# A change to a kernel

A Trainium2 kernel in raw Bass. Each change is traced through the code before it is run; then its result is given, and at the end why.

## The inputs

The reference program's inputs, by name, type and shape:

~~~text
x: float32 [2, 512, 128]
ctx_768: float32 [2, 32, 96]
mask_BxS_bf0: bool [2, 512]
mask_BxS2_bf0: bool [2, 32]
L0_xattn_ln1_w: float32 [128]
L0_xattn_ln1_b: float32 [128]
L0_xattn_qkv_w: float32 [128, 384]
L0_xattn_qkv_b: float32 [384]
L0_xattn_proj_w: float32 [128, 128]
L0_xattn_proj_b: float32 [128]
L0_xattn_ln2_w: float32 [128]
L0_xattn_ln2_b: float32 [128]
L0_xattn_q_w: float32 [128, 128]
L0_xattn_q_b: float32 [128]
L0_xattn_k_w: float32 [96, 128]
L0_xattn_k_b: float32 [128]
L0_xattn_v_w: float32 [96, 128]
L0_xattn_v_b: float32 [128]
L0_xattn_out_w: float32 [128, 128]
L0_xattn_out_b: float32 [128]
L0_xattn_ln3_w: float32 [128]
L0_xattn_ln3_b: float32 [128]
L0_xattn_mlp1_w: float32 [128, 512]
L0_xattn_mlp1_b: float32 [512]
L0_xattn_mlp2_w: float32 [512, 128]
L0_xattn_mlp2_b: float32 [128]
L1_xattn_Wq1: float32 [128, 1024]
L1_xattn_Wk1: float32 [128, 1024]
L1_xattn_Wv1: float32 [128, 1024]
L1_xattn_Wo1: float32 [1024, 128]
L1_xattn_bo1: float32 [128]
L1_xattn_Wq2: float32 [128, 1024]
L1_xattn_Wk2: float32 [96, 1024]
L1_xattn_Wv2: float32 [96, 1024]
L1_xattn_Wo2: float32 [1024, 128]
L1_xattn_bo2: float32 [128]
L1_xattn_Wp: float32 [128, 1024]
L1_xattn_bp: float32 [1024]
L1_xattn_W2: float32 [512, 128]
L1_xattn_b2: float32 [128]
L1_xattn_g1: float32 [128]
L1_xattn_be1: float32 [128]
L1_xattn_g2: float32 [128]
L1_xattn_be2: float32 [128]
L1_xattn_g3: float32 [128]
L1_xattn_be3: float32 [128]
L2_xattn_wq1: float32 [1024, 128]
L2_xattn_wk1: float32 [1024, 128]
L2_xattn_wv1: float32 [1024, 128]
L2_xattn_wo1: float32 [128, 1024]
L2_xattn_bo1: float32 [128]
L2_xattn_wq2: float32 [1024, 128]
L2_xattn_wk2: float32 [1024, 96]
L2_xattn_wv2: float32 [1024, 96]
L2_xattn_wo2: float32 [128, 1024]
L2_xattn_bo2: float32 [128]
L2_xattn_w_geglu: float32 [1024, 128]
L2_xattn_b_geglu: float32 [1024]
L2_xattn_w_ffout: float32 [128, 512]
L2_xattn_b_ffout: float32 [128]
L2_xattn_ln1_g: float32 [128]
L2_xattn_ln1_b: float32 [128]
L2_xattn_ln2_g: float32 [128]
L2_xattn_ln2_b: float32 [128]
L2_xattn_ln3_g: float32 [128]
L2_xattn_ln3_b: float32 [128]
L3_xattn_n1_w: float32 [128]
L3_xattn_n1_b: float32 [128]
L3_xattn_n2_w: float32 [128]
L3_xattn_n2_b: float32 [128]
L3_xattn_n3_w: float32 [128]
L3_xattn_n3_b: float32 [128]
L3_xattn_q1_w: float32 [128, 1024]
L3_xattn_k1_w: float32 [128, 1024]
L3_xattn_v1_w: float32 [128, 1024]
L3_xattn_o1_w: float32 [1024, 128]
L3_xattn_o1_b: float32 [128]
L3_xattn_q2_w: float32 [128, 1024]
L3_xattn_k2_w: float32 [96, 1024]
L3_xattn_v2_w: float32 [96, 1024]
L3_xattn_o2_w: float32 [1024, 128]
L3_xattn_o2_b: float32 [128]
L3_xattn_ff1_w: float32 [128, 1024]
L3_xattn_ff1_b: float32 [1024]
L3_xattn_ff2_w: float32 [512, 128]
L3_xattn_ff2_b: float32 [128]
~~~

## The kernel

This version passes the check below. Parts that the changes do not touch are left out, as marked.

~~~python
import concourse.bass as bass
from concourse import mybir
from contextlib import ExitStack
B, T, C = 2, 512, 128
NT = B * T // 128
TB = T // 128
S, CE = 32, 96
H = 16
D0 = C // H
D = 64
HID = 512
FC = HID // 128
G0 = 4
NG = H // G0
TURNS = H // 2
LOOP_LAYERS = 3
ROW_MASK, ROW_MAX = 3 * D0, 3 * D0 + 1
BIG = 1e30
class Steps:
    def __init__(self, engine, semaphore):
        self.engine, self.semaphore, self.base, self.n = engine, semaphore, 0, 0
    def add(self, instruction):
        instruction.then_inc(self.semaphore, 1)
        self.n += 1
    def wait(self):
        self.engine.wait_ge(self.semaphore, self.base + self.n)
    def enter(self, index, per_turn):
        kept = (self.base, self.n, per_turn)
        self.base, self.n = self.base + self.n + index * per_turn, 0
        return kept
    def leave(self, kept, turns):
        base, n, per_turn = kept
        assert self.n == per_turn, (self.n, per_turn)
        self.base, self.n = base, n + turns * per_turn
def decoder_stack_kernel(nc, x_in, ctx_t, tgt_mask, enc_mask, consts, w0_qk, w0, wk0, vec0, rows0,
                         w_attn, w_ctx, w_cross, w_ff, vec, rows, out):
    f32, f32r, bf16, u8 = mybir.dt.float32, mybir.dt.float32r, mybir.dt.bfloat16, mybir.dt.uint8
    ALU = mybir.AluOpType
    ACT = mybir.ActivationFunctionType
    X = mybir.AxisListType.X
    EPS = 1e-5
    SCALE0 = float(D0) ** -0.5
    SCALE = float(D) ** -0.5
# ... lines 44 to 46 left out
    with ctx:
        def sb(name, shape, dt=f32):
            return ctx.enter_context(nc.sbuf_tensor(name, shape, dt))
        def sem(name):
            return ctx.enter_context(nc.semaphore(name))
        x = sb("x", [128, NT, C])
        xhat = sb("xhat", [128, NT, C])
        hT = sb("hT", [128, NT * 128])
# ... lines 55 to 62 left out
        ident, tri = cst[:, 0:128], cst[:, 128:256]
        sQ, tQ, sK, tK = (cst[:, 256 + n:257 + n] for n in range(4))
        head_mask = cst[:, 260:260 + H]
        ident_bf = sb("ident_bf", [128, 128], bf16)
        tri_bf = sb("tri_bf", [128, 128], bf16)
        ones_row = sb("ones_row", [1, 128])
        ctxT = sb("ctxT", [CE, B * S])
        wqk = sb("wqk", [128, 2 * 128 + 2])
# ... lines 71 to 85 left out
        QX = sb("QX", [128, 4, T], f32r)
        KX = sb("KX", [128, 4, T], f32r)
        KB = sb("KB", [128, 4, T], f32r)
        QB = sb("QB", [128, 4, T], f32r)
        V = sb("V", [128, B, TB, C])
# ... lines 91 to 110 left out
        OS = V[:, 0, :, :].rearrange("p t c -> p (t c)")
        QH, KH, QX0 = QX[:, 0, :], QX[:, 1, :], QX[:, 2, :]
        KX0, QM = KX[:, 0:2, :], KX[:, 2:4, :]
        Qt = sb("Qt", [128, T])
        Kt = sb("Kt", [128, T])
        mcol0 = sb("mcol0", [128, TB, 128])
        room = sb("room", [128, 2 * G0 * TB * T])
# ... lines 118 to 134 left out
        tmr = sb("tmr", [1, B, T], bf16)
        onehot = sb("onehot", [1, 128], bf16)
        km8 = sb("km8", [128, NT], u8)
        keep = sb("keep", [128, NT])
        ps = ctx.enter_context(nc.psum_tensor("ps", [128, 8, 512], f32))
        consts_loaded, x_loaded, masks_loaded = sem("consts_loaded"), sem("x_loaded"), sem("masks_loaded")
        w0_loaded, wqk_loaded = sem("w0_loaded"), sem("wqk_loaded")
# ... lines 142 to 151 left out
        q0_ready, q0_hi, q0_done = sem("q0_ready"), sem("q0_hi"), sem("q0_done")
        k0_ready, k0_hi, k0_done = sem("k0_ready"), sem("k0_hi"), sem("k0_done")
        d0_ready, d0_max = sem("d0_ready"), sem("d0_max")
        m0_ready, m0_done = sem("m0_ready"), sem("m0_done")
        s0_ready, s0_exp, s0_masked = sem("s0_ready"), sem("s0_exp"), sem("s0_masked")
        vg_done, o0_ready, o0_copied = sem("vg_done"), sem("o0_ready"), sem("o0_copied")
# ... lines 158 to 175 left out
        ATTN, CROSS, FF = range(3)
        UNITS = H * B
        UNITS0 = NG * B
        LAST = TURNS - 1
        def half_nth(L, part, b):
            return (L * 3 + part) * B + b + 1
        def nth(l, i, k, per, e):
            return (l * UNITS + i * 4 + k) * per + e + 1
        def qk_nth(l, i, k, per=1, e=0):
            return nth(l, i, k, per, e) + 2 * per
        def couple_nth(l, i, b):
            return (l * TURNS + i) * B + b + 1
        def pairs_nth(l, i):
            return (l * TURNS + i) * 2 + 2
        def of_pair(i, n):
            if isinstance(i, int):
                return wa[:, i, n * C:(n + 1) * C]
            return wa[:, bass.ds(i, 1), n * C:(n + 1) * C].rearrange("p a n -> p (a n)")
        def score_bank(n):
            return (0, 1, 6, 7)[n % 4]
        def rows_of(b):
            return slice(b * TB, (b + 1) * TB)
        def cols_of(b):
            return slice(b * T, (b + 1) * T)
        @block.sync
        def _(sp):
# ... lines 202 to 206 left out
            sp.dma_start(r0[:, :, :], rows0.partition_broadcast(128)).then_inc(w0_loaded, 16)
            sp.dma_start(wqk[:, :], w0_qk[0, :, :]).then_inc(wqk_loaded, 16)
            def layer_loads(l, first):
                layer = bass.ds(l, 1)
# ... lines 211 to 216 left out
                if first:
                    sp.wait_ge(o0_ready, UNITS0)
                else:
                    sp.wait_ge(op_ready, l * TURNS * B)
# ... lines 221 to 228 left out
            with sp.Fori(1, NG) as g:
                sp.wait_ge(k0_done, g * B)
                sp.dma_start(wqk[:, :], w0_qk[bass.ds(g, 1), :, :].rearrange("a p n -> (a p) n"))\
                  .then_inc(wqk_loaded, 16)
            layer_loads(0, True)
            with sp.Fori(1, LOOP_LAYERS) as l:
# ... lines 235 to 240 left out
        def _(pool):
# ... lines 242 to 249 left out
            pool.memset(QB[:, :, :].bitcast(f32), 0.0).then_inc(zeroed, 1)
            pool.memset(onehot[:, :], 0.0).then_inc(zeroed, 1)
            pool.memset(pick[:, :, :], 0.0).then_inc(zeroed, 1)
            pool.wait_ge(zeroed, 5)
            pool.memset(mcol0[:, :, :], 0.0).then_inc(setup_done, 1)
            pool.memset(Vg[:, :, :, :, :], 0.0).then_inc(setup_done, 1)
            pool.memset(KB[:, :, :].bitcast(f32), 1.0).then_inc(setup_done, 1)
# ... lines 257 to 262 left out
            def inverse_std(L, part, halves=range(B)):
                for b in halves:
                    pool.wait_ge(ln_var, half_nth(L, part, b))
                    steps.add(pool.tensor_tensor(veps[:, rows_of(b)], mv[:, rows_of(b), 1], eps[:, rows_of(b)],
                                                 ALU.add))
                    steps.wait()
                    pool.tensor_tensor(rstd[:, rows_of(b)], veps[:, rows_of(b)], mhalf[:, rows_of(b)], ALU.pow)\
                        .then_inc(ln_rstd, 1)
            def add_bias(L, part, row):
                for b in range(B):
                    pool.wait_ge(ln_xhat, half_nth(L, part, b))
                    pool.tensor_tensor(x[:, rows_of(b), :], x[:, rows_of(b), :],
                                       row.unsqueeze(1).to_broadcast([128, TB, C]), ALU.add).then_inc(bias_added, 1)
            def normalise_cross(L):
                for n in range(NT):
                    pool.wait_ge(c_rec, L * NT + n + 1)
                    p = Pc[:, n % 2, :].rearrange("p (h s) -> p h s", s=S)
                    pool.tensor_tensor(p, p, crec[:, n % 2, :].unsqueeze(2).to_broadcast([128, H, S]),
                                       ALU.mult).then_inc(c_norm, 1)
                    if n == NT - 2:
                        inverse_std(L, FF, (0,))
                inverse_std(L, FF, (1,))
            def zero_diagonal(u, b):
                for t in range(TB):
                    pool.wait_ge(s0_exp, (u * TB + t) * 2 + 2)
                    pool.wait_ge(pad_written, u * TB + t + 1)
                    pool.tensor_tensor(pool_pad[:, :], mhalf[:, 0:1], mhalf[:, 0:1], ALU.add)\
                        .then_inc(pad_written, 1)
                    blk = P0[:, b, :, t * T + t * 128:t * T + (t + 1) * 128]
                    pool.affine_select(out=blk, in_=blk, compare_op=ALU.is_ge, fill=0.0, base=0,
                                       pattern=[[0, G0], [1, 128]], channel_multiplier=-1).then_inc(s0_masked, 1)
            inverse_std(0, ATTN)
            pool.wait_ge(w0_loaded, 64)
# ... lines 296 to 327 left out
        def _(act):
            for b in range(B):
                act.dma_start(x[:, rows_of(b), :], x_dram[:, rows_of(b), :]).then_inc(x_loaded, 16)
            def finish_ln(L, part, scale, bias, l=None, halves=range(B)):
                for b in halves:
                    act.wait_ge(ln_turned, half_nth(L, part, b))
                    act.activation(hT[:, cols_of(b)], ps[:, 6 + b, :], ACT.Identity, bias=bias, scale=scale)\
                       .then_inc(ln_hT, 1)
                    if l is not None:
                        act.activation(hTh[:, cols_of(b)], ps[:, 6 + b, :], ACT.Identity, bias=bias, scale=scale)\
                           .then_inc(ln_hi, 1)
            def turn_out(L, n):
                act.wait_ge(ct_ready, L * NT + n + 1)
                if n >= 2:
                    act.wait_ge(co_ready, L * NT + n - 1)
                act.activation(P2T[:, n % 2, :, :].rearrange("p j t -> p (j t)"), ps[:, 2 + n % 2, :],
                               ACT.Copy).then_inc(ct_done, 1)
            def cross_act(L, scale, ff_scale, ff_bias):
                for n in range(NT):
                    act.wait_ge(c_sub, L * NT + n + 1)
                    if n >= 2:
                        act.wait_ge(ct_ready, L * NT + n - 1)
                    act.activation(Pc[:, n % 2, :], Ec[:, n % 2, :], ACT.Exp, scale=scale).then_inc(c_exp, 1)
                    if n >= 1:
                        turn_out(L, n - 1)
                turn_out(L, NT - 1)
                finish_ln(L, FF, ff_scale, ff_bias, halves=(0,))
            act.wait_ge(consts_loaded, 32)
            act.wait_ge(kv2_ready, 1)
            act.activation(K2T[:, :], ps[:, 4, 0:B * S], ACT.Identity, bias=v0[:, 10:11]).then_inc(kv2_done, 1)
            act.activation(V2T[:, :], ps[:, 4, B * S:2 * B * S], ACT.Identity, bias=v0[:, 11:12])\
               .then_inc(kv2_done, 1)
            finish_ln(0, ATTN, v0[:, 0:1], v0[:, 1:2])
            for b in range(B):
                act.wait_ge(g_ready, b + 1)
                act.activation(Gm[:, b, :], ps[:, b, :], ACT.Copy).then_inc(g_done, 1)
            for b in range(B):
                act.wait_ge(u_ready, b + 1)
                act.activation(Um[:, b, :, :].rearrange("p j c -> p (j c)"), ps[:, 4 + b, :], ACT.Copy)\
                   .then_inc(u_done, 1)
            def q_hi(u):
                act.wait_ge(q0_ready, u + 1)
                act.activation(QH[:, :], ps[:, 6, :], ACT.Identity, bias=wqk[:, 256:257]).then_inc(q0_hi, 1)
            def k_hi(u):
                act.wait_ge(k0_ready, u + 1)
                act.activation(KH[:, :], ps[:, 6, :], ACT.Identity, bias=wqk[:, 257:258]).then_inc(k0_hi, 1)
            def exps0(u, b, t):
                for j2 in range(2):
                    act.wait_ge(s0_ready, (u * TB + t) * 2 + j2 + 1)
                    act.activation(P0[:, b, 2 * j2:2 * j2 + 2, t * T + t * 128:(t + 1) * T],
                                   ps[:, 2 + 2 * j2:4 + 2 * j2, 0:T - t * 128], ACT.Exp, scale=SCALE0)\
                       .then_inc(s0_exp, 1)
            def sums_out(u):
                act.wait_ge(o0_ready, u + 1)
                act.activation(OS, ps[:, 7, :], ACT.Copy).then_inc(o0_copied, 1)
            def unit0_act(u, b, first=False, last=False):
                if not last:
                    q_hi(u + 1)
                exps0(u, b, 0)
                if not last:
                    k_hi(u + 1)
                for t in range(1, TB):
                    exps0(u, b, t)
                if not first:
                    sums_out(u - 1)
            q_hi(0)
            k_hi(0)
            unit0_act(0, 0, first=True)
            unit0_act(1, 1)
            with act.Fori(1, NG - 1) as g:
                for b in range(B):
                    unit0_act(g * B + b, b)
            for b in range(B):
                unit0_act(UNITS0 - B + b, b, last=b == B - 1)
            sums_out(UNITS0 - 1)
            for b in range(B):
                act.wait_ge(ot0_ready, b + 1)
                act.activation(OT0[:, cols_of(b)], ps[:, b, :], ACT.Copy).then_inc(ot0_done, 1)
            finish_ln(0, CROSS, v0[:, 2:3], v0[:, 3:4])
            cross_act(0, SCALE0, v0[:, 4:5], v0[:, 5:6])
            for b in range(B):
                for j in range(FC):
# ... lines 410 to 412 left out
                    act.wait_ge(f_ready, n + 1)
                    act.activation(uT[:, b, j, :], ps[:, 2 * (n % 2), :], ACT.Gelu, bias=v0[:, 6 + j:7 + j])\
                       .then_inc(f_gelu, 1)
            act.wait_ge(setup_done, 12)
            with act.Fori(0, LOOP_LAYERS) as l:
                def weights_hi(i, n):
                    act.activation(Wh[:, n, :], of_pair(i, n), ACT.Copy).then_inc(w_hi, 1)
# ... lines 420 to 422 left out
                for n, dst in enumerate((K2b, V2b)):
                    act.wait_ge(kv2_ready, 1 + l * 2 + n + 1)
                    for e in range(2):
                        half = slice(64 * e, 64 * e + 64)
                        ins = act.activation(
                            dst[half, :, :, e * S:(e + 1) * S].rearrange("p j b s -> p (j b) s"),
# ... lines 429 to 443 left out
                def halves(e):
                    return slice(64 * e, 64 * e + 64), slice(64 - 64 * e, 128 - 64 * e)
                def q_hi_parts(i, k, slot):
                    act.wait_ge(qk_ready, qk_nth(l, i, k))
                    for e in range(2):
                        own = halves(e)[0]
                        act.activation(QX[own, slot + e, :], ps[own, 6, :], ACT.Copy)
                        act.activation(QB[own, slot + e, :], ps[own, 6, :], ACT.Copy).then_inc(qk_hi, 1)
                def k_hi_parts(i, k, slot):
                    act.wait_ge(qk_ready, qk_nth(l, i, k))
                    for e in range(2):
                        own, other = halves(e)
                        act.activation(KX[own, slot + e, :], ps[own, 6, :], ACT.Copy)
                        act.activation(KX[other, slot + e, :], ps[own, 6, :], ACT.Copy).then_inc(qk_hi, 1)
                def v_out(i, b):
                    act.wait_ge(v_ready, couple_nth(l, i, b))
                    act.activation(V[:, b, :, :].rearrange("p t c -> p (t c)"), ps[:, 6, :], ACT.Copy)\
                       .then_inc(v_done, 1)
                def exps(i, k, e):
                    act.wait_ge(s_ready, nth(l, i, k, 2, e))
                    act.activation(Pt[:, k, 2 * e:2 * e + 2, :], ps[:, 2 * e:2 * e + 2, :], ACT.Exp,
                                   scale=SCALE).then_inc(s_exp, 1)
                def sums_out(i, b):
                    act.wait_ge(o_ready, couple_nth(l, i, b))
                    act.activation(Os, ps[:, 7, :], ACT.Copy).then_inc(o_copied, 1)
                def unit(i, k, first=False):
                    more = not (i is LAST and k >= 2)
                    if k == 3:
# ... lines 472 to 508 left out
        def _(dve):
            steps = Steps(dve, dve_step)
            def ln_stats(L, part, b, x_ready, x_nth):
                dve.wait_ge(x_ready, x_nth)
                for n in range(b * TB, (b + 1) * TB):
                    ins = dve.bn_stats(stats[:, n, :], x[:, n, :])
                steps.add(ins)
                steps.wait()
                dve.memset(dve_pad[:, :], 0.0)
                for n in range(b * TB, (b + 1) * TB):
                    ins = dve.bn_aggr(mv[:, n, :], stats[:, n, :])
                ins.then_inc(ln_var, 1)
            def ln_normalise(L, part, b):
                dve.wait_ge(ln_rstd, half_nth(L, part, b))
                for n in range(b * TB, (b + 1) * TB):
                    ins = dve.tensor_scalar(xhat[:, n, :], x[:, n, :], mv[:, n, 0:1], rstd[:, n:n + 1],
                                            ALU.subtract, ALU.mult)
                ins.then_inc(ln_xhat, 1)
            def layer_norm(L, part, x_ready, x_nth):
                for b in range(B):
                    ln_stats(L, part, b, x_ready, x_nth(b))
                for b in range(B):
                    ln_normalise(L, part, b)
            def cross_dve(L):
                def softmax(n):
                    dve.wait_ge(c_ready, L * NT + n + 1)
                    sc = ps[:, score_bank(n), :].rearrange("p (h s) -> p h s", s=S)
                    steps.add(dve.tensor_reduce(cmax[:, n % 2, :], sc, X, ALU.max))
                    steps.wait()
                    if n >= 2:
                        dve.wait_ge(c_exp, L * NT + n - 1)
                    dve.tensor_tensor(Ec[:, n % 2, :].rearrange("p (h s) -> p h s", s=S), sc,
                                      cmax[:, n % 2, :].unsqueeze(2).to_broadcast([128, H, S]),
                                      ALU.subtract).then_inc(c_sub, 1)
                def sums(n):
                    dve.wait_ge(c_exp, L * NT + n + 1)
                    steps.add(dve.tensor_reduce(csum[:, n % 2, :],
                                                Pc[:, n % 2, :].rearrange("p (h s) -> p h s", s=S), X, ALU.add))
                    steps.wait()
                    if n >= 2:
                        dve.wait_ge(c_norm, L * NT + n - 1)
                    dve.reciprocal(crec[:, n % 2, :], csum[:, n % 2, :]).then_inc(c_rec, 1)
                def add_out(n):
                    dve.wait_ge(bias_added, half_nth(L, CROSS, n // TB))
                    dve.wait_ge(co_ready, L * NT + n + 1)
                    dve.tensor_tensor(x[:, n, :], ps[:, 4 + n % 2, 0:C], x[:, n, :], ALU.add).then_inc(c_added, 1)
# ... lines 555 to 569 left out
            def ff_out(L):
                for b in range(B):
                    dve.wait_ge(bias_added, half_nth(L, FF, b))
                    dve.wait_ge(fo_ready, L * B + b + 1)
                    dve.tensor_tensor(x[:, rows_of(b), :], ps[:, 4 + b, :].rearrange("p (t c) -> p t c", c=C),
                                      x[:, rows_of(b), :], ALU.add).then_inc(ff_added, 1)
                    ln_stats(L + 1, ATTN, b, ff_added, L * B + b + 1)
            dve.wait_ge(consts_loaded, 32)
            dve.tensor_copy(ident_bf[:, :], ident).then_inc(bf_done, 1)
            dve.tensor_copy(tri_bf[:, :], tri).then_inc(bf_done, 1)
            layer_norm(0, ATTN, x_loaded, lambda b: 32)
            dve.wait_ge(zeroed, 5)
            for t in range(TB):
                dve.memset(pick[32 * t:32 * t + 1, t, :], 1.0).then_inc(setup_done, 1)
            dve.wait_ge(masks_loaded, 48)
            dve.tensor_scalar(tmr[:, :, :], tm8[:, :, :], -BIG, None, ALU.mult).then_inc(masks_done, 1)
            steps.add(dve.tensor_scalar(keep[:, :], km8[:, :], -1.0, 1.0, ALU.mult, ALU.add))
            steps.add(dve.tensor_scalar(em[:, :, :], em8[:, :, :], -BIG, None, ALU.mult))
            steps.add(dve.tensor_scalar(keepn[:, :, :], em8[:, :, :], -1.0, 1.0, ALU.mult, ALU.add))
            steps.wait()
            steps.add(dve.tensor_reduce(poison[:, 0:B], keepn[:, :, :], X, ALU.add))
            steps.wait()
            steps.add(dve.reciprocal(poison[:, B:2 * B], poison[:, 0:B]))
            steps.wait()
            steps.add(dve.tensor_scalar(poison[:, 2 * B:3 * B], poison[:, B:2 * B], 0.0, None, ALU.mult))
            dve.wait_ge(kv2_done, 2)
            for b in range(B):
                for src, dst in ((K2T, Ec), (V2T, Pc)):
                    ins = dve.tensor_tensor(dst[:, b, :].rearrange("p (h s) -> p h s", s=S),
                                            src[:, b * S:(b + 1) * S].unsqueeze(1).to_broadcast([128, H, S]),
                                            head_mask.unsqueeze(2).to_broadcast([128, H, S]), ALU.mult)
                ins.then_inc(blocks_done, 1)
            dve.wait_ge(w0_loaded, 64)
            for b in range(B):
# ... lines 604 to 610 left out
                for t in range(TB):
                    n = b * TB + t
                    dve.tensor_scalar(Vaug[:, n, :, 0:D0], Vaug[:, n, :, 0:D0], keep[:, n:n + 1], None, ALU.mult)
                    ins = dve.tensor_copy(Vaug[:, n, :, D0], keep[:, n:n + 1].to_broadcast([128, H]))
                ins.then_inc(v0_done, 1)
            for b in range(B):
                dve.wait_ge(qb_ready, b + 1)
                steps.add(dve.tensor_tensor(cross_bias[:, b, :].rearrange("p (h s) -> p h s", s=S),
                                            ps[0:1, 6 + b, :].rearrange("p (h s) -> p h s", s=S),
                                            em[:, b, :].unsqueeze(1).to_broadcast([1, H, S]), ALU.add))
                steps.wait()
                dve.tensor_scalar(cross_bias[:, b, :], cross_bias[:, b, :], poison[:, 2 * B + b:2 * B + b + 1], None,
                                  ALU.add).then_inc(cross_bias_done, 1)
            def q_part(u):
                dve.wait_ge(q0_hi, u + 1)
                steps.add(dve.tensor_scalar(Qt[:, :], ps[:, 6, :], wqk[:, 256:257], tQ, ALU.add, ALU.mult))
                steps.wait()
                dve.scalar_tensor_tensor(out=QX0[:, :], in0=QH[:, :].bitcast(f32), scalar=sQ, in1=Qt[:, :],
                                         op0=ALU.mult, op1=ALU.add).then_inc(q0_done, 1)
            def k_part(u, parity):
                dve.wait_ge(k0_hi, u + 1)
                steps.add(dve.tensor_scalar(Kt[:, :], ps[:, 6, :], wqk[:, 257:258], tK, ALU.add, ALU.mult))
                steps.wait()
                dve.scalar_tensor_tensor(out=KX0[:, parity, :], in0=KH[:, :].bitcast(f32), scalar=sK, in1=Kt[:, :],
                                         op0=ALU.mult, op1=ALU.add).then_inc(k0_done, 1)
            mcol0_heads = mcol0[:, :, :].rearrange("p t (j r) -> p t j r", r=32)
            def maxima0(u):
                for t in range(TB):
                    for j in range(G0):
                        dve.wait_ge(d0_ready, (u * TB + t) * G0 + j + 1)
                        dve.tensor_reduce(mcol0_heads[:, t, j, ROW_MAX:ROW_MAX + 1], ps[:, j % 2, 0:(t + 1) * 128],
                                          X, ALU.max, negate=True).then_inc(d0_max, 1)
            def outputs0(u, heads, cols, b):
                dve.wait_ge(o0_turned, u + 1)
                o = ps[:, 7, :].rearrange("p (t j d) -> p t j d", j=G0, d=32)
                r = rden0[:, b, :].rearrange("p (t j) -> p t j", j=G0)
                steps.add(dve.reciprocal(r, o[:, :, :, D0]))
                steps.wait()
                for t in range(TB):
                    ins = dve.tensor_tensor(O0[:, b * TB + t, cols].rearrange("p (j d) -> p j d", d=D0),
                                            o[:, t, :, 0:D0], r[:, t, :].unsqueeze(2).to_broadcast([128, G0, D0]),
                                            ALU.mult)
                ins.then_inc(o0_done, 1)
            def values_of(u, g, b):
                if isinstance(u, int) and u < 2:
                    pass
                else:
                    dve.wait_ge(o0_ready, u - 1)
                for t in range(TB):
                    ins = dve.tensor_copy(Vg[:, b, t, :, 0:D0 + 1], Vaug[:, b * TB + t, heads_at(g), :])
                ins.then_inc(vg_done, 1)
            def heads_at(g):
                return bass.ds(g * G0, G0)
            def cols_at(g):
                return bass.ds(g * (G0 * D0), G0 * D0)
            def unit0(g, b, first=False, last=False, normalise=True):
                u = g * B + b
                dve.wait_ge(m0_ready, u + 1)
                dve.tensor_tensor(QM[:, b, :], ps[:, 6, :], QX0[:, :].bitcast(f32), ALU.add).then_inc(m0_done, 1)
                if normalise:
                    outputs0(u - 2, heads_at(g - 1), cols_at(g - 1), b)
                if not last:
                    dve.wait_ge(m0_done, u + 1)
                    q_part(u + 1)
                    k_part(u + 1, (b + 1) % 2)
                values_of(u, g, b)
                if not last:
                    maxima0(u + 1)
            dve.wait_ge(setup_done, 12)
            dve.wait_ge(wqk_loaded, 16)
            q_part(0)
            k_part(0, 0)
            maxima0(0)
            unit0(0, 0, first=True, normalise=False)
            unit0(0, 1, normalise=False)
            with dve.Fori(1, NG - 1) as g:
# ... lines 687 to 702 left out
            with dve.Fori(0, LOOP_LAYERS) as l:
                kept_l = steps.enter(l, 3 * B + 2 * NT)
                def weights_lo(i, n):
                    dve.wait_ge(w_hi, pairs_nth(l, i) - 1 + n)
                    dve.tensor_tensor(Wl[:, n, :], of_pair(i, n), Wh[:, n, :].bitcast(f32),
                                      ALU.subtract).then_inc(w_lo, 1)
# ... lines 709 to 717 left out
                def lo_parts(i, k, slot):
                    dve.wait_ge(qk_hi, qk_nth(l, i, k, 2, 1))
                    for e in range(2):
                        own, other = slice(64 * e, 64 * e + 64), slice(64 - 64 * e, 128 - 64 * e)
                        if k % 2 == 0:
                            ins = dve.tensor_tensor(QX[other, slot + e, :], ps[own, 6, :],
                                                    QX[own, slot + e, :].bitcast(f32), ALU.subtract)
                        else:
                            ins = dve.tensor_tensor(KB[own, slot + e, :], ps[own, 6, :],
                                                    KX[own, slot + e, :].bitcast(f32), ALU.subtract)
                    ins.then_inc(qk_lo, 1)
                def maximum(i, k, t):
                    dve.wait_ge(d_ready, nth(l, i, k, TB, t))
                    dve.tensor_reduce(mcol[:, t:t + 1], ps[:, 4 + t % 2, :], X, ALU.max, negate=True)\
                       .then_inc(d_max, 1)
                def inverse_sums(i, b):
                    dve.wait_ge(l_ready, couple_nth(l, i, b))
                    dve.reciprocal(Lr, ps[:, 5, 0:2 * 128]).then_inc(l_rec, 1)
                def normalise(i, b):
                    dve.wait_ge(o_copied, couple_nth(l, i, b))
                    dve.wait_ge(l_spread, couple_nth(l, i, b))
                    dve.tensor_tensor(On, ps[:, 7, :], Os, ALU.mult).then_inc(o_norm, 1)
                def add_output(i, b):
                    dve.wait_ge(op_ready, couple_nth(l, i, b))
                    dve.tensor_tensor(x[:, rows_of(b), :], ps[:, 7, :].rearrange("p (t c) -> p t c", c=C),
                                      x[:, rows_of(b), :], ALU.add).then_inc(o_done, 1)
                def unit(i, k, first=False, last=False):
                    e = k % 2
                    before = (i, 0) if k >= 2 else None if first else (i - 1, 1)
# ... lines 747 to 791 left out
                for b in range(B):
                    for j in range(FC):
                        n = b * FC + j
                        dve.wait_ge(f_gelu, (l + 1) * B * FC + n + 1)
                        dve.scalar_tensor_tensor(out=uT[:, b, j, :], in0=ps[:, 2 * (n % 2) + 1, :],
                                                 scalar=vl[:, 6 + j:7 + j], in1=gl[:, n % 2, :],
                                                 op0=ALU.add, op1=ALU.mult).then_inc(f_u, 1)
                ff_out(l + 1)
                steps.leave(kept_l, LOOP_LAYERS)
        @block.tensor
        def _(pe):
            def turn_ln(L, part, halves=range(B)):
                for b in halves:
                    pe.wait_ge(ln_xhat, half_nth(L, part, b))
                    for t in range(TB):
                        mm = pe.transpose(ps[:, 6 + b, t * 128:(t + 1) * 128], xhat[:, b * TB + t, :], ident)
                    mm.then_inc(ln_turned, 1)
# ... lines 809 to 822 left out
                def turn(n):
                    pe.wait_ge(c_norm, L * NT + n + 1)
                    if n >= 2:
                        pe.wait_ge(ct_done, L * NT + n - 1)
                    for j in range(4):
                        mm = pe.transpose(ps[:, 2 + n % 2, j * 128:(j + 1) * 128], Pc[:, n % 2, j * 128:(j + 1) * 128],
                                          ident)
                    mm.then_inc(ct_ready, 1)
                def outs(n):
                    pe.wait_ge(ct_done, L * NT + n + 1)
                    if n >= 2:
                        pe.wait_ge(c_added, L * NT + n - 1)
                    for j in range(4):
                        mm = pe.matmul(ps[:, 4 + n % 2, 0:C], P2T[:, n % 2, j, :], Um[:, n // TB, j, :],
                                       start=j == 0, stop=j == 3)
                    mm.then_inc(co_ready, 1)
# ... lines 839 to 851 left out
            def ff_pe(L, hidden, w_out, used):
                def outs(b):
                    pe.wait_ge(*used(b * FC + FC - 1))
                    for t in range(TB):
                        for j in range(FC):
                            mm = pe.matmul(ps[:, 4 + b, t * C:(t + 1) * C], uT[:, b, j, t * 128:(t + 1) * 128],
                                           w_out[:, j, :], start=j == 0, stop=j == FC - 1)
                    mm.then_inc(fo_ready, 1)
                def hid(n):
                    b, j = n // FC, n % FC
                    if j == 0:
                        pe.wait_ge(ln_hT, half_nth(L, FF, b))
                    if n >= 2:
                        pe.wait_ge(*used(n - 2))
                    for bank, w in hidden(n, j):
                        mm = pe.matmul(ps[:, bank, :], w, hT[:, cols_of(b)], start=True, stop=True)
                    mm.then_inc(f_ready, 1)
                for n in range(FC + 2):
# ... lines 870 to 882 left out
            for b in range(B):
                pe.wait_ge(ln_hT, b + 1)
                for t in range(TB):
                    n = b * TB + t
                    mm = pe.matmul(ps[:, 2 + b, t * C:(t + 1) * C], hT[:, n * 128:(n + 1) * 128], w0_v, start=True,
                                   stop=True)
                mm.then_inc(v0_ready, 1)
            for b in range(B):
                pe.wait_ge(blocks_done, b + 1)
                pe.matmul(ps[:, b, :], w0_qT, Ec[:, b, :], start=True, stop=True).then_inc(g_ready, 1)
                pe.matmul(ps[0:1, 6 + b, :], v0[:, 12:13], Ec[:, b, :], start=True, stop=True).then_inc(qb_ready, 1)
            for b in range(B):
                for j in range(4):
                    mm = pe.matmul(ps[:, 4 + b, j * C:(j + 1) * C], Pc[:, b, j * 128:(j + 1) * 128], w0_out,
                                   start=True, stop=True)
                mm.then_inc(u_ready, 1)
            def q_proj(u, b):
                pe.matmul(ps[:, 6, :], wqk[:, 0:128], hT[:, cols_of(b)], start=True, stop=True).then_inc(q0_ready, 1)
            def k_proj(u, b):
                pe.wait_ge(q0_done, u + 1)
                pe.matmul(ps[:, 6, :], wqk[:, 128:256], hT[:, cols_of(b)], start=True, stop=False)
                pe.matmul(ps[:, 6, :], onehot[:, :], tmr[:, b, :], start=False, stop=True).then_inc(k0_ready, 1)
            def row_max_scores(u, b, t, j, fresh):
                if t == 0 and j == 0:
                    pe.wait_ge(k0_done, u + 1)
                if not fresh:
                    pe.wait_ge(d0_max, (u * TB + t) * G0 + j - 1)
                w = (t + 1) * 128
                rows_j = slice(32 * j, 32 * j + 32)
                pe.matmul(ps[:, j % 2, 0:w], QX0[rows_j, t * 128:w], KX0[rows_j, b, 0:w], start=True, stop=False)
                pe.matmul(ps[:, j % 2, w - 128:w], ident_bf[:, :], tri_bf[:, :], start=False, stop=True)\
                  .then_inc(d0_ready, 1)
            def turned_scores(u, b, t, fresh):
                for j2 in range(2):
                    if not (fresh and t == 0):
                        pe.wait_ge(s0_exp, (u * TB + t) * 2 + j2 - 1)
                    for jj in range(2):
                        rows_j = slice(32 * (2 * j2 + jj), 32 * (2 * j2 + jj) + 32)
                        mm = pe.matmul(ps[:, 2 + 2 * j2 + jj, 0:T - t * 128], KX0[rows_j, b, t * 128:(t + 1) * 128],
                                       QM[rows_j, b, t * 128:T], start=True, stop=True)
                    mm.then_inc(s0_ready, 1)
            pieces0 = [(j, s) for j in range(G0) for s in range(TB)]
            def weighted0(b, pieces):
                for j, s in pieces:
                    mm = pe.matmul(ps[32 * j:32 * j + 32, 7, s * 128:T], Vg[:, b, s, j, :],
                                   P0[:, b, j, s * T + s * 128:(s + 1) * T], start=s == 0, stop=s == TB - 1)
                return mm
            def turn_sums(u):
                pe.wait_ge(o0_copied, u + 1)
                for t in range(TB):
                    mm = pe.transpose(ps[:, 7, t * 128:(t + 1) * 128], OS[:, t * 128:(t + 1) * 128], ident)
                mm.then_inc(o0_turned, 1)
            def unit0(u, b, first=False, last=False, next_group=None, turns=True):
                pe.wait_ge(d0_max, (u + 1) * TB * G0)
                for t in range(TB):
                    mm = pe.transpose(ps[:, 6, t * 128:(t + 1) * 128], mcol0[:, t, :], ident)
                mm.then_inc(m0_ready, 1)
                if turns:
                    turn_sums(u - 2)
                pe.wait_ge(m0_done, u + 1)
                if not last:
                    if next_group is not None:
                        pe.wait_ge(wqk_loaded, next_group * 16 + 16)
                    q_proj(u + 1, (b + 1) % 2)
                turned_scores(u, b, 0, first)
                if not last:
                    k_proj(u + 1, (b + 1) % 2)
                if not first:
                    pe.wait_ge(s0_masked, u * TB)
                    pe.wait_ge(vg_done, u)
                    if turns:
                        pe.wait_ge(o0_done, u - 1)
                for t in range(1, TB):
                    turned_scores(u, b, t, False)
                    if not first:
                        weighted0((b + 1) % 2, pieces0[t - 1:t])
                if not first:
                    weighted0((b + 1) % 2, pieces0[3:4])
                for e in range(TB * G0):
                    if not last:
                        row_max_scores(u + 1, (b + 1) % 2, e // G0, e % G0, False)
                    if not first and e < 12:
                        mm = weighted0((b + 1) % 2, pieces0[4 + e:5 + e])
                if not first:
                    mm.then_inc(o0_ready, 1)
            pe.wait_ge(bf_done, 2)
            pe.wait_ge(masks_done, 1)
            pe.wait_ge(setup_done, 12)
            pe.wait_ge(cross_bias_done, B)
            pe.wait_ge(g_done, B)
            pe.wait_ge(v0_done, B)
            pe.wait_ge(u_done, B)
            pe.wait_ge(wqk_loaded, 16)
            q_proj(0, 0)
            k_proj(0, 0)
            for e in range(TB * G0):
                row_max_scores(0, 0, e // G0, e % G0, e < 2)
            unit0(0, 0, first=True, turns=False)
            unit0(1, 1, next_group=1, turns=False)
            with pe.Fori(1, NG - 1) as g:
                unit0(g * B, 0)
                unit0(g * B + 1, 1, next_group=g + 1)
            unit0(UNITS0 - 2, 0)
            unit0(UNITS0 - 1, 1, last=True)
            turn_sums(UNITS0 - 2)
            pe.wait_ge(s0_masked, UNITS0 * TB)
            pe.wait_ge(vg_done, UNITS0)
            pe.wait_ge(o0_done, UNITS0 - 1)
            weighted0(1, pieces0).then_inc(o0_ready, 1)
            turn_sums(UNITS0 - 1)
            for b in range(B):
                pe.wait_ge(o0_done, UNITS0 - B + b + 1)
                for t in range(TB):
                    mm = pe.transpose(ps[:, b, t * 128:(t + 1) * 128], O0[:, b * TB + t, :], ident)
                mm.then_inc(ot0_ready, 1)
            for b in range(B):
# ... lines 999 to 1007 left out
            with pe.Fori(0, LOOP_LAYERS) as l:
# ... lines 1009 to 1027 left out
                def project(i, k):
                    n, cols = k % 2, cols_of((k // 2 + 1) % 2)
                    if k // 2 != 0:
                        pe.wait_ge(w_lo, pairs_nth(l, 0 if k < 0 else i + 1) - 1 + n)
                    pe.matmul(ps[:, 6, :], Wh[:, n, :], hTh[:, cols], start=True, stop=False)
                    pe.matmul(ps[:, 6, :], Wl[:, n, :], hTh[:, cols], start=False, stop=False)
                    pe.matmul(ps[:, 6, :], Wh[:, n, :], hTl[:, cols], start=False, stop=True).then_inc(qk_ready, 1)
                def values(i, b):
                    for t in range(TB):
                        n = b * TB + t
                        mm = pe.matmul(ps[:, 6, t * C:(t + 1) * C], hT[:, n * 128:(n + 1) * 128], of_pair(i, 2),
                                       start=True, stop=True)
                    mm.then_inc(v_ready, 1)
                def row_max_scores(i, k, t, fresh=False):
                    if not fresh:
                        pe.wait_ge(d_max, nth(l, i, k, TB, t) - 2)
                    pe.matmul(ps[:, 4 + t % 2, :], QX[:, k % 4, t * 128:(t + 1) * 128], KX[:, k % 4, :],
                              start=True, stop=True).then_inc(d_ready, 1)
                def turned_scores(i, k, e, fresh):
                    if not fresh:
                        pe.wait_ge(s_exp, nth(l, i, k, 2, e) - 2)
                    for s in range(2 * e, 2 * e + 2):
                        keys = slice(s * 128, (s + 1) * 128)
                        pe.matmul(ps[:, s, :], KX[:, k, keys], QX[:, k, :], start=True, stop=False)
                        mm = pe.matmul(ps[:, s, :], KB[:, k, keys], QB[:, k, :], start=False, stop=True)
                    mm.then_inc(s_ready, 1)
                def weighted(b, s):
                    for e in range(2):
                        mm = pe.matmul(ps[64 * e:64 * e + 64, 7, :], V[:, b, s, 64 * e:64 * e + 64],
                                       Pt[:, 2 * b + e, s, :], start=s == 0, stop=s == TB - 1)
                    if s == TB - 1:
                        mm.then_inc(o_ready, 1)
                def denominators(i, b):
                    pe.wait_ge(p_sum, nth(l, i, 2 * b + 1, 1, 0))
                    for e in range(2):
                        for t in range(TB):
                            mm = pe.matmul(ps[32 * t:32 * t + 32, 5, e * 128:(e + 1) * 128], ones[:, :],
                                           Psum[:, 2 * b + e, t * 128:(t + 1) * 128], start=True, stop=True)
                    mm.then_inc(l_ready, 1)
                def spread_inverse(i, b):
                    pe.wait_ge(l_rec, couple_nth(l, i, b))
                    pe.wait_ge(o_copied, couple_nth(l, i, b))
                    for t in range(TB):
                        for e in range(2):
                            mm = pe.matmul(ps[64 * e:64 * e + 64, 7, t * 128:(t + 1) * 128], pick[:, t, :],
                                           Lr[:, e * 128:(e + 1) * 128], start=True, stop=True)
                    mm.then_inc(l_spread, 1)
                def out_rows(i, b):
                    pe.wait_ge(o_norm, couple_nth(l, i, b))
                    for t in range(TB):
                        mm = pe.matmul(ps[:, 7, t * C:(t + 1) * C], On[:, t * 128:(t + 1) * 128], of_pair(i, 3),
                                       start=True, stop=True)
                    mm.then_inc(op_ready, 1)
                def unit(i, k, first=False, last=False):
                    b, e = k // 2, k % 2
                    before = (i, 0) if b == 1 else None if first else (i - 1, 1)
                    none_before = first and k == 0
                    more = not (i is LAST and k >= 2)
                    pe.wait_ge(d_max, nth(l, i, k, TB, TB - 1))
                    pe.transpose(ps[0:TB, 5, 0:128], mcol[:, 0:TB], ident).then_inc(m_ready, 1)
                    if not last:
                        if e == 1 and more:
# ... lines 1090 to 1162 left out
def kernel(**inputs):
# ... lines 1164 to 1191 left out
    def chunks(w):
        return w.reshape(-1, 128, w.shape[1]).transpose(1, 0, 2).reshape(128, -1)
# ... lines 1194 to 1200 left out
    def three(first, second, third, turned=True):
        second = a[n2 + second]
        return a[n1 + first], second.T if turned else second, a[n3 + third]
    def stack(*parts):
        return _np.stack([_np.concatenate(layer, axis=-1) for layer in zip(*parts)])
    def by_head(ws):
        return [w.T.reshape(H, D, C) for w in ws]
    def out_by_head(ws):
        return [w.reshape(H, D, C) for w in ws]
    def pair_cols(ws):
        return [w.reshape(C, H // 2, 2 * D).transpose(1, 0, 2) for w in ws]
    def pair_rows(ws):
        return [w.reshape(H // 2, 2 * D, C) for w in ws]
    def by_pair(ws):
        return [w.reshape(H // 2, 128, C).transpose(1, 0, 2) for w in ws]
# ... lines 1216 to 1222 left out
    def col(ws):
        return [w.reshape(-1, 128).T for w in ws]
# ... lines 1225 to 1237 left out
    for name, v in arrays.items():
        args.append(nc.dram_tensor(name, v.shape, _mybir.dt.from_np(v.dtype), kind="ExternalInput").ap())
    out = nc.dram_tensor("out", (B, T, C), _mybir.dt.float32, kind="ExternalOutput").ap()
# ... lines 1241 to 1244 left out
~~~

## The check

Each version is built for the chip and then run in the instruction-level simulator with its race detector on. The run must end, and the outputs must be finite and agree with the reference within bounds. A version can fail by a data race, a semaphore race, a deadlock, NaN or inf, wrong values, a read of memory that it has not written, or a refusal by the build. The simulator fills memory that was never written with NaN and refuses most reads of bytes that still belong to an earlier tile.

## Change 1, to the kernel above

~~~diff
--- before.py
+++ after.py
@@ -367,10 +367,10 @@
                    .then_inc(u_done, 1)
             def q_hi(u):
                 act.wait_ge(q0_ready, u + 1)
-                act.activation(QH[:, :], ps[:, 6, :], ACT.Identity, bias=wqk[:, 256:257]).then_inc(q0_hi, 1)
+                act.activation(QH[:, :], ps[:, 0, :], ACT.Identity, bias=wqk[:, 256:257]).then_inc(q0_hi, 1)
             def k_hi(u):
                 act.wait_ge(k0_ready, u + 1)
-                act.activation(KH[:, :], ps[:, 6, :], ACT.Identity, bias=wqk[:, 257:258]).then_inc(k0_hi, 1)
+                act.activation(KH[:, :], ps[:, 1, :], ACT.Identity, bias=wqk[:, 257:258]).then_inc(k0_hi, 1)
             def exps0(u, b, t):
                 for j2 in range(2):
                     act.wait_ge(s0_ready, (u * TB + t) * 2 + j2 + 1)
@@ -383,10 +383,8 @@
             def unit0_act(u, b, first=False, last=False):
                 if not last:
                     q_hi(u + 1)
-                exps0(u, b, 0)
-                if not last:
                     k_hi(u + 1)
-                for t in range(1, TB):
+                for t in range(TB):
                     exps0(u, b, t)
                 if not first:
                     sums_out(u - 1)
@@ -623,22 +621,23 @@
                                   ALU.add).then_inc(cross_bias_done, 1)
             def q_part(u):
                 dve.wait_ge(q0_hi, u + 1)
-                steps.add(dve.tensor_scalar(Qt[:, :], ps[:, 6, :], wqk[:, 256:257], tQ, ALU.add, ALU.mult))
+                steps.add(dve.tensor_scalar(Qt[:, :], ps[:, 0, :], wqk[:, 256:257], tQ, ALU.add, ALU.mult))
                 steps.wait()
                 dve.scalar_tensor_tensor(out=QX0[:, :], in0=QH[:, :].bitcast(f32), scalar=sQ, in1=Qt[:, :],
                                          op0=ALU.mult, op1=ALU.add).then_inc(q0_done, 1)
             def k_part(u, parity):
                 dve.wait_ge(k0_hi, u + 1)
-                steps.add(dve.tensor_scalar(Kt[:, :], ps[:, 6, :], wqk[:, 257:258], tK, ALU.add, ALU.mult))
+                steps.add(dve.tensor_scalar(Kt[:, :], ps[:, 1, :], wqk[:, 257:258], tK, ALU.add, ALU.mult))
                 steps.wait()
                 dve.scalar_tensor_tensor(out=KX0[:, parity, :], in0=KH[:, :].bitcast(f32), scalar=sK, in1=Kt[:, :],
                                          op0=ALU.mult, op1=ALU.add).then_inc(k0_done, 1)
             mcol0_heads = mcol0[:, :, :].rearrange("p t (j r) -> p t j r", r=32)
             def maxima0(u):
                 for t in range(TB):
-                    for j in range(G0):
-                        dve.wait_ge(d0_ready, (u * TB + t) * G0 + j + 1)
-                        dve.tensor_reduce(mcol0_heads[:, t, j, ROW_MAX:ROW_MAX + 1], ps[:, j % 2, 0:(t + 1) * 128],
+                    for j2 in range(2):
+                        dve.wait_ge(d0_ready, (u * TB + t) * 2 + j2 + 1)
+                        dve.tensor_reduce(mcol0_heads[:, t, 2 * j2:2 * j2 + 2, ROW_MAX],
+                                          ps[:, 2 * j2:2 * j2 + 2, 0:(t + 1) * 128],
                                           X, ALU.max, negate=True).then_inc(d0_max, 1)
             def outputs0(u, heads, cols, b):
                 dve.wait_ge(o0_turned, u + 1)
@@ -897,21 +896,40 @@
                                    start=True, stop=True)
                 mm.then_inc(u_ready, 1)
             def q_proj(u, b):
-                pe.matmul(ps[:, 6, :], wqk[:, 0:128], hT[:, cols_of(b)], start=True, stop=True).then_inc(q0_ready, 1)
+                pe.matmul(ps[:, 0, :], wqk[:, 0:128], hT[:, cols_of(b)], start=True, stop=True).then_inc(q0_ready, 1)
             def k_proj(u, b):
-                pe.wait_ge(q0_done, u + 1)
-                pe.matmul(ps[:, 6, :], wqk[:, 128:256], hT[:, cols_of(b)], start=True, stop=False)
-                pe.matmul(ps[:, 6, :], onehot[:, :], tmr[:, b, :], start=False, stop=True).then_inc(k0_ready, 1)
-            def row_max_scores(u, b, t, j, fresh):
-                if t == 0 and j == 0:
+                pe.matmul(ps[:, 1, :], wqk[:, 128:256], hT[:, cols_of(b)], start=True, stop=False)
+                pe.matmul(ps[:, 1, :], onehot[:, :], tmr[:, b, :], start=False, stop=True).then_inc(k0_ready, 1)
+            def row_max_scores(u, b, t, j2, first=False):
+                if t == 0 and j2 == 0:
                     pe.wait_ge(k0_done, u + 1)
-                if not fresh:
-                    pe.wait_ge(d0_max, (u * TB + t) * G0 + j - 1)
+                elif t == 0:
+                    if not first:
+                        pe.wait_ge(s0_exp, u * TB * 2 - 1)
+                else:
+                    pe.wait_ge(d0_max, (u * TB + t) * 2 + j2 - 1)
                 w = (t + 1) * 128
-                rows_j = slice(32 * j, 32 * j + 32)
-                pe.matmul(ps[:, j % 2, 0:w], QX0[rows_j, t * 128:w], KX0[rows_j, b, 0:w], start=True, stop=False)
-                pe.matmul(ps[:, j % 2, w - 128:w], ident_bf[:, :], tri_bf[:, :], start=False, stop=True)\
-                  .then_inc(d0_ready, 1)
+                for j in (2 * j2, 2 * j2 + 1):
+                    rows_j = slice(32 * j, 32 * j + 32)
+                    pe.matmul(ps[:, j, 0:w], QX0[rows_j, t * 128:w], KX0[rows_j, b, 0:w], start=True, stop=False)
+                    mm = pe.matmul(ps[:, j, w - 128:w], ident_bf[:, :], tri_bf[:, :], start=False, stop=True)
+                mm.then_inc(d0_ready, 1)
+            def turn_maxima(u, t):
+                if t < TB - 1:
+                    pe.wait_ge(d0_max, (u * TB + t) * 2 + 2)
+                mm = pe.transpose(ps[:, 6, t * 128:(t + 1) * 128], mcol0[:, t, :], ident)
+                if t == TB - 1:
+                    mm.then_inc(m0_ready, 1)
+            def maxima_and_scores(u, b, first=False, between=()):
+                for n in range(2 * TB):
+                    t, j2 = n // 2, n % 2
+                    row_max_scores(u, b, t, j2, first)
+                    if j2 == 1 and t > 0:
+                        turn_maxima(u, t - 1)
+                    if between:
+                        mm = weighted0((b + 1) % 2, between[n])
+                        if n == 2 * TB - 1:
+                            mm.then_inc(o0_ready, 1)
             def turned_scores(u, b, t, fresh):
                 for j2 in range(2):
                     if not (fresh and t == 0):
@@ -921,7 +939,7 @@
                         mm = pe.matmul(ps[:, 2 + 2 * j2 + jj, 0:T - t * 128], KX0[rows_j, b, t * 128:(t + 1) * 128],
                                        QM[rows_j, b, t * 128:T], start=True, stop=True)
                     mm.then_inc(s0_ready, 1)
-            pieces0 = [(j, s) for j in range(G0) for s in range(TB)]
+            pieces0 = [(j, s) for s in range(TB) for j in range(G0)]
             def weighted0(b, pieces):
                 for j, s in pieces:
                     mm = pe.matmul(ps[32 * j:32 * j + 32, 7, s * 128:T], Vg[:, b, s, j, :],
@@ -933,20 +951,18 @@
                     mm = pe.transpose(ps[:, 7, t * 128:(t + 1) * 128], OS[:, t * 128:(t + 1) * 128], ident)
                 mm.then_inc(o0_turned, 1)
             def unit0(u, b, first=False, last=False, next_group=None, turns=True):
-                pe.wait_ge(d0_max, (u + 1) * TB * G0)
-                for t in range(TB):
-                    mm = pe.transpose(ps[:, 6, t * 128:(t + 1) * 128], mcol0[:, t, :], ident)
-                mm.then_inc(m0_ready, 1)
+                if not last:
+                    pe.wait_ge(d0_max, (u + 1) * TB * 2 - 1)
+                    if next_group is not None:
+                        pe.wait_ge(wqk_loaded, next_group * 16 + 16)
+                    q_proj(u + 1, (b + 1) % 2)
+                    k_proj(u + 1, (b + 1) % 2)
+                pe.wait_ge(d0_max, (u + 1) * TB * 2)
+                turn_maxima(u, TB - 1)
                 if turns:
                     turn_sums(u - 2)
                 pe.wait_ge(m0_done, u + 1)
-                if not last:
-                    if next_group is not None:
-                        pe.wait_ge(wqk_loaded, next_group * 16 + 16)
-                    q_proj(u + 1, (b + 1) % 2)
                 turned_scores(u, b, 0, first)
-                if not last:
-                    k_proj(u + 1, (b + 1) % 2)
                 if not first:
                     pe.wait_ge(s0_masked, u * TB)
                     pe.wait_ge(vg_done, u)
@@ -955,16 +971,13 @@
                 for t in range(1, TB):
                     turned_scores(u, b, t, False)
                     if not first:
-                        weighted0((b + 1) % 2, pieces0[t - 1:t])
-                if not first:
-                    weighted0((b + 1) % 2, pieces0[3:4])
-                for e in range(TB * G0):
-                    if not last:
-                        row_max_scores(u + 1, (b + 1) % 2, e // G0, e % G0, False)
-                    if not first and e < 12:
-                        mm = weighted0((b + 1) % 2, pieces0[4 + e:5 + e])
-                if not first:
-                    mm.then_inc(o0_ready, 1)
+                        weighted0((b + 1) % 2, pieces0[(t - 1) * 1:t * 1])
+                if not last:
+                    rest = pieces0[3 * 1:]
+                    maxima_and_scores(u + 1, (b + 1) % 2,
+                                      between=() if first else [rest[13 * n // 8:13 * (n + 1) // 8] for n in range(8)])
+                elif not first:
+                    weighted0((b + 1) % 2, pieces0[3 * 1:]).then_inc(o0_ready, 1)
             pe.wait_ge(bf_done, 2)
             pe.wait_ge(masks_done, 1)
             pe.wait_ge(setup_done, 12)
@@ -975,8 +988,7 @@
             pe.wait_ge(wqk_loaded, 16)
             q_proj(0, 0)
             k_proj(0, 0)
-            for e in range(TB * G0):
-                row_max_scores(0, 0, e // G0, e % G0, e < 2)
+            maxima_and_scores(0, 0, first=True)
             unit0(0, 0, first=True, turns=False)
             unit0(1, 1, next_group=1, turns=False)
             with pe.Fori(1, NG - 1) as g:
~~~

### Trace

1. The hunks in order.
- ACT `q_hi`/`k_hi`: sources move from bank 6 to banks 0 and 1.
- ACT `unit0_act`: `k_hi(u + 1)` moves before `exps0(u, b, 0)`.
- DVE `q_part`/`k_part`: sources move to banks 0 and 1.
- DVE `maxima0`: two heads per reduce, from `ps[:, 2*j2:2*j2+2]` (banks 0-1, then 2-3); `d0_ready` and `d0_max` count 8 per unit instead of 16.
- PE `q_proj`/`k_proj`: write banks 0 and 1; the `q0_done` wait is removed.
- PE `row_max_scores`: head j goes to bank j (0..3), with new waits on `s0_exp` and `d0_max`. New helpers `turn_maxima` (bank 6, `m0_ready`) and `maxima_and_scores`.
- `pieces0`: s outer, j inner (bank 7).
- PE `unit0`: projections first, the last maxima transpose after them, remaining weighted pieces interleaved.
- PE prologue: `maxima_and_scores(0, 0, first=True)`.

2. Counts. PE increments `d0_ready` once per (t, j2), 8 per unit; DVE waits `(u*4+t)*2+j2+1` and increments `d0_max` 8 times per unit. `unit0(0)` waits `d0_max >= 7`, then `>= 8`; `unit0(7)` waits 64. The 7th reduce is (t=3, j2=0), the last reader of banks 0-1, so the projections may overwrite them. `m0_ready` rises once per unit, at t=3. `o0_ready`: none in u=0, one each in u=1..6 (at n=7), one in the `elif` of u=7, one after the loop: 8 = `UNITS0`. These agree.

3. Banks 0 and 1 between projection and scores. `q_proj(u+1)` writes bank 0, ACT reads it after `q0_ready`, DVE after `q0_hi`; bank 1 likewise through `k0_ready`, `k0_hi`. `row_max_scores` at t=0, j2=0 waits `k0_done >= u+1`. Does that cover bank 0 now that the `q0_done` wait is gone? In `q_part` the read of bank 0 is followed by `steps.wait()`, so it is complete before `k_part` begins. The write of `QX0` precedes the `steps.wait()` of `k_part` on the same engine, and this path to `QX0` goes through the same in-order DVE queue. Bank 0 is closed by `steps.wait()`. In the prologue `g_done >= B` frees banks 0-1.

4. Banks 2 and 3 are now shared. `turned_scores` writes `ps[:, 2 + 2*j2 + jj]`: j2=0 gives banks 2, 3; j2=1 gives banks 4, 5. `exps0` reads `ps[:, 2+2*j2:4+2*j2]` and increments `s0_exp` once per (t, j2): for unit u the increments are number `(u*4+t)*2+j2+1`. Unit 0: t=0 gives 1, 2; t=3 gives 7 (banks 2-3) and 8 (banks 4-5).

5. Scores overwriting banks 2-3 after the exps. `row_max_scores(u+1, t=0, j2=1)` waits `s0_exp >= u*TB*2 - 1` with its own argument u. Called from `unit0(0)` the argument is 1: 1*8-1 = 7, the exp of (unit 0, t=3, j2=0), the last reader of banks 2-3. `first` is not forwarded in that call, so it defaults to False and the wait is issued. Middle trip, argument 4: 31 = (3*4+3)*2+1, the matching exp. Last, argument 7: 55 = (6*4+3)*2+1. The wait names exactly the right increment. In the prologue banks 2-3 held `v0_ready` data, released by `v0_done >= B`.

6. Later t in banks 0-3. The wait `d0_max >= (u*4+t)*2+j2-1` equals the number of reduce (t-1, j2): for u=0, t=1, j2=1 it is 2, the reduce of banks 2-3 at t=0. Same bank pair, read finished.

7. Turned scores overwriting banks 2-3 after the maxima. `unit0(u)` waits `d0_max >= (u+1)*8` before `turned_scores(u, b, 0)`, so DVE has left banks 2-3. The next `maxima0(u+1)` read of them needs `d0_ready` from step 5's matmuls, which follow exp 7; ACT and DVE therefore never read banks 2-3 together. ACT's remaining exp reads banks 4-5 only.

8. Row tiles. The Trainium skill, PSUM page, states that different row tiles must not write one bank at the same time. The score matmul of head j (32 rows at 32j) writes bank j, followed by the full-height `ident_bf` matmul into that bank; heads now have a bank each. The move from `turned_scores` head 0/1 in banks 2-3 to heads 2/3 in those banks is separated by the `s0_exp` wait of step 5, which implies those matmuls completed. `start=True` clears bank j's bits, sets columns 0:w, and the triangle accumulates on w-128:w.

9. Bank 6 and `mcol0`. `turn_maxima(u+1, 0)` writes bank 6 after `pe.wait_ge(m0_done, u + 1)` in the same unit, so the DVE read for `QM` is complete. It waits `d0_max >= (u*4+t)*2+2`, both reduces of row t. DVE reads bank 6 only after `m0_ready`, attached to the t=3 transpose; the Trainium skill, TensorE page, says matmuls start and end in program order, so t=0..2 have landed. Each transpose overwrites disjoint columns and nothing accumulates there. DVE rewrites `mcol0[:, t]` for u+1 only after waiting `m0_ready >= u+1`. In the prologue bank 6 is released by `cross_bias_done`.

10. Bank 7 with the new piece order. Each j writes quadrant j; s=0 has `start`, clearing only that quadrant, as the same PSUM page gives the zero region (bank times written quadrants). Per j the order remains s=0..3. Three pieces go in the t loop; `rest` has 13, cut at 0,1,3,4,6,8,9,11,13, no slice empty, so `weighted0` always returns `mm`. For u=7 the `elif` issues all 13. The waits on `s0_masked`, `vg_done`, `o0_done` still precede the first piece.

11. Is there a cycle? PE unit 0: projections of 1, transpose, `m0_ready`=1, waits `m0_done`. DVE gives it without needing ACT. ACT runs `q_hi(1)`, `k_hi(1)`, then the exps, which PE feeds. DVE `q_part(1)`, `k_part(1)` give `k0_done`=2. `values_of(u)` waits `o0_ready >= u-1`, given in PE unit u-1. `turn_sums(u-2)` waits `o0_copied >= u-1`, from ACT unit u-1, which needs only PE unit u-1. `wqk_loaded` for group g+1 is waited at the start of `unit0(2g+1)`; SP needs `k0_done >= 2g+2`, produced from projections issued in PE unit 2g. Every wait points backwards.

12. `QH`/`KH` reuse: `q_hi(u+1)` follows `q0_ready`, behind `d0_max`, behind `k0_done` of unit u. `QX0` is rewritten after `m0_done`, behind all score matmuls of u. Ordered.

13. Operands. The reduce output `mcol0_heads[:, t, 2*j2:2*j2+2, ROW_MAX]` is [128, 2] with step 32; the input [128, 2, w] steps one bank, a single PSUM input of fp32. No memory is added. The epilogue transposes into banks 0-1 wait `o0_done`, later on DVE than every reduce. Lines 687 to 702 (DVE loop tail) are left out.

14. Weighing. No step found an unordered access, a cycle or a changed value. The riskiest new access is the score write into banks 2-3 against `exps0`, closed by `pe.wait_ge(s0_exp, u * TB * 2 - 1)`; next is `QX0` without the `q0_done` wait, resting on `k0_done`. The version should pass.

Verdict before the run: it passes the check (chance of passing: 85 in 100).

### Result

The version failed with a data race.

~~~text
RaceCondition: Single-core race (core 0)
READ(room) without proper synchronization with prior op WRITE(room) which is Pool instruction #39, but this READ is only synchronized with Pool instructions through #37.
Prior Instruction I-225 :  PL TensorScalarAffineSelect out=[dt.float32@room_set+8192:[[16384, 128], [2048, 4], [1, 128]]] in=[R[Pool_zero], dt.float32@room_set+8192:[[16384, 128], [2048, 4], [1, 128]]] base=0 pattern=[[0, 4], [1, 128]] channel_multiplier=-1 compare_op=AluOpType.is_ge fill_value=nan  update:S[s0_masked]++1
Current Instruction I-3078 :  PE Matmult out=[dt.float32@ps_set+396800:[[4096, 32], [1, 512]]] in=[dt.float32@room_set+14336:[[16384, 128], [1, 512]], dt.float32@Vg_set+608:[[1024, 128], [1, 32]]] start_tensor_calc=True stop_tensor_calc=False tile_size=(128, 32) tile_position=(0, 96) 
~~~

## Trying a fix

PE read I-3078 conflicts with Pool write I-225. With P0 likely laid over `room`, half b=1 starts at 8192, and 14336 = 8192 + 3 * 2048 is its head 3, s=0, at tile position 96: the first piece of `rest`. `unit0(1, 1)` waits `s0_masked >= 4`, which covers unit 0 (likely Pool #37), while #39 is likely unit 1's t=0 mask. The change's call passes `(b + 1) % 2` to `maxima_and_scores`, and `mm = weighted0((b + 1) % 2, between[n])` flips it again, so PE reads the current unit's half. The repair must use the parity of unit u-1, which equals that of u+1, the helper's own b. `row_max_scores` needs that same b, so only the `weighted0` argument changes. The `elif` and the t loop flip once, correctly.

~~~diff
--- before.py
+++ after.py
@@ -928,5 +928,5 @@
                         turn_maxima(u, t - 1)
                     if between:
-                        mm = weighted0((b + 1) % 2, between[n])
+                        mm = weighted0(b, between[n])
                         if n == 2 * TB - 1:
                             mm.then_inc(o0_ready, 1)
~~~

In `unit0(1, 1)` all sixteen pieces now read half 0 of P0 and Vg, which `s0_masked >= 4` and `vg_done >= 1` cover; later units alternate the same way. No count, wait or allocation changes. The remaining risk is a fault hidden so far, chiefly the removed `q0_done` wait, where `QX0` rests on the later `k0_done` of the same DVE queue, or the left-out DVE loop tail. Recounting banks 0 to 3, 6 and 7 found nothing else. Chance of passing: 90 in 100.

The patched version passed the check.

The run confirms that the flipped half was the only fault the check finds; the patched version was not run on a chip. The patch cures the fault, adds no wait and takes back no part of the change. The printed code shows no other place with the double flip. The try's reading of Pool #37 and #39 and of `P0` over `room` rests on left-out lines, and it says likely for both.

## Why change 1 failed

The rule comes from the Trainium skill, "Trainium Architecture — The Big Picture": engines run in parallel and are ordered only through semaphores. A wait therefore covers only the accesses that are ordered before the increments it counts.

In the original kernel the same `weighted0((b + 1) % 2, ...)` call stood in `unit0`, where `b` is the unit's own, so the waits on `s0_masked` and `vg_done` covered the half read.

A chip would be harmed (not run): whatever the timing, in units 1 to 6 bank 7 mixes three pieces of one batch with 13 of the other. In `unit0(1, 1)` the piece at `n = 0` also reads `Vg[:, 1]` with only `vg_done >= 1` waited, which does not count the copy of unit 1.

The trace in hindsight. Step 10 stopped short: "The waits on `s0_masked`, `vg_done`, `o0_done` still precede the first piece." That holds as an order of issue, but the waits do not cover the half that the later pieces read. The step checked piece order, cuts and quadrants, and never evaluated the first argument of `weighted0` inside `maxima_and_scores`.

Step 5 had followed the shifted argument `u + 1` into the helper; the shifted `b` in the same call was not followed. Both lines are printed in the diff.

Step 14 is false in reporting no unordered access and no changed value. The counts in steps 2, 5 and 10 recount correctly. Its two named risks, the `s0_exp` wait and the dropped `q0_done` wait, also stand in the patched version, whose pass settles them only for the simulator.

To carry over. When a call moves into a helper that is invoked with shifted arguments such as `u + 1` and `(b + 1) % 2`, substitute real values for every index of the moved call. Then check that the buffer half it reads is the one it is meant to read, and that the preceding waits cover that half.
